# A change to a kernel

A Trainium2 kernel in raw Bass. Each change is traced through the code before it is run; then its result is given, and at the end why.

## The inputs

From the reference program:

~~~python
kernel_name = 'mk_seq_preln_d1_jaxref_r8_a8cc95'
~~~

The reference program's inputs, by name, type and shape:

~~~text
L0_attn_x: float32 [1, 2048, 256]
L0_attn_w_qkv: float32 [384, 256]
L0_attn_w_proj: float32 [256, 256]
L0_attn_q_gain: float32 [16]
L0_ffn_w_router: float32 [256, 8]
L0_ffn_w1: float32 [8, 256, 176]
L0_ffn_w2: float32 [8, 176, 256]
L0_ffn_w3: float32 [8, 256, 176]
L0_ffn_ws1: float32 [256, 352]
L0_ffn_ws2: float32 [352, 256]
L0_ffn_ws3: float32 [256, 352]
~~~

## The kernel

This version passes the check below. Parts that the changes do not touch are left out, as marked.

~~~python
from contextlib import ExitStack
import numpy as np
import concourse.bass as bass
from concourse import mybir
ALU = mybir.AluOpType
ACT = mybir.ActivationFunctionType
AX = mybir.AxisListType.X
F32 = mybir.dt.float32
F32R = mybir.dt.float32r
BF16 = mybir.dt.bfloat16
I32 = mybir.dt.int32
P = 128
T = 2048
D = 256
KD = D // P
NT = T // P
CH = 512
TPC = CH // P
NC = T // CH
NH, NKV, HD = 16, 4, 16
HPG = NH // NKV
QKV = (NH + 2 * NKV) * HD
HS = HPG + 1
SLOT = 64
KR = 3 * HD + 2
PAIRS = HPG // 2
VW = 32
GROUP = 128
E, F, FS = 8, 176, 352
# ... lines 30 to 32 left out
FLAT = NC * SH
TILES = (2 * T - E) // P + E
NYO = 4
SPARE = TILES - 2 * T // P
ROWS = E * T + SPARE * P
PADS = 15
ID, WEIGHT = D, D + 1
ROW = D + 2
RMS_EPS = 1.1920929e-07
LN_EPS = 1e-05
SCALE = HD ** -0.5
SMALL_STEPS = 11
EXP_LOW, EXP_HIGH = -80.0, 70.0
NPB = 4
NSB = 3
LAG = 2
# ... lines 49 to 56 stand in the diff
SHARED_PIECES, EARLY_PIECES, POOL_PIECES = KD + 1, 9, 15
# ... lines 58 to 73 stand in the diff
    1: [("out", 1, 3)], 4: [("out", 0, 0)], 5: [("step", 0, 0)], 6: [("step", 1, 0)], 8: [("step", 2, 0)],
    9: [("step", 3, 0)], 12: [("out", 0, 1)], 14: [("step", 4, 0)], 15: [("step", 5, 0)], 16: [("step", 0, 1)],
    17: [("step", 1, 1)], 18: [("step", 6, 0)], 19: [("step", 2, 1)], 20: [("step", 3, 1)], 22: [("step", 7, 0)],
    24: [("out", 0, 2)], 26: [("step", 4, 1)], 27: [("step", 5, 1)], 28: [("step", 0, 2)], 29: [("step", 1, 2)],
    30: [("step", 6, 1)], 31: [("step", 2, 2)], 32: [("step", 3, 2)], 34: [("step", 7, 1)], 37: [("step", 4, 2)],
}
STEPS = 8
AFTER = {
    (0, 0): [("out", 0, 3), ("step", 5, 2)], (1, 0): [("step", 6, 2), ("step", 0, 3), ("step", 1, 3)],
    (2, 0): [("step", 2, 3)], (2, 1): [("step", 3, 3)], (3, 0): [("step", 7, 2)],
    (5, 0): [("step", 4, 3), ("step", 5, 3)], (6, 0): [("step", 6, 3)], (7, 1): [("step", 7, 3)],
# ... lines 85 to 93 stand in the diff
EXP_AFTER = {1: 2, 6: 3}
LOW_PIECES = {3: range(0, 3), 11: range(3, 5), 23: range(5, EARLY_PIECES)}
def shared_rows(m):
    return P if m < SH - 1 else FS - (SH - 1) * P
def first_col(u):
    j, kt = UNITS[u]
    return max(0, kt - TPC * j) * P
def on_diagonal(u):
    j, kt = UNITS[u]
    return kt >= TPC * j
def build(nc, x, w_qkv, w_proj, q_gain, w_router, w1, w2, w3, ws1, ws2, ws3, rope_cos, rope_sin, out):
    x_t = x.rearrange("a (t p) d -> (a p) t d", p=P)
    out_t = out.rearrange("a (t p) d -> (a p) t d", p=P)
    with ExitStack() as ctx:
        def sb(name, shape, dt, where=ctx):
            return where.enter_context(nc.sbuf_tensor(name, shape, dt))
        def sem(name):
            return ctx.enter_context(nc.semaphore(name))
        ident = sb("ident", [P, P], F32)
# ... lines 113 to 117 left out
        levels = sb("levels", [P, NT], F32)
# ... lines 119 to 146 left out
        qk = sb("qk", [P, 2, PAIRS + 1, T], F32R, attn)
# ... lines 148 to 151 left out
        hid_hi = sb("hid_hi", [P, 2, CH], F32R)
        hid_lo = sb("hid_lo", [P, 2, CH], F32R)
        tail = ExitStack()
        xs_3 = sb("xs_3", [P, 2, TPC, ROW], F32, tail)
# ... lines 156 to 161 left out
        sb("hold_xs_3", [P, 2 * TPC * ROW - 8 * P * KD], F32, last)
        yT_hi = sb("yT_hi", [P, KD, CH], F32R, last)
        yT_lo = sb("yT_lo", [P, KD, CH], F32R, last)
        res = sb("res", [P, TPC, D], F32, last)
        xs_0 = sb("xs_0", [P, 2, TPC, ROW], F32, last)
        cmp_ = sb("cmp_", [P, 2, TPC, E, E], F32, last)
        xs_1 = sb("xs_1", [P, 2, TPC, ROW], F32, last)
        last.close()
        moe = ExitStack()
        xg = sb("xg", [P, NXG, ROW], F32, moe)
# ... lines 172 to 175 left out
        moe.close()
        xs_of = [xs_0, xs_1, xs_0, xs_3]
        sb("hold_parity", [P, (PAIRS + 1) * T], F32)
        prep = ExitStack()
        qkv = sb("qkv", [P, NT, QKV], F32, prep)
# ... lines 181 to 187 stand in the diff
        part1 = sb("part1", [P, QKV * D // P], BF16, prep)
        part2 = sb("part2", [P, QKV * D // P + QKV * D // P // GROUP], BF16, prep)
        xT_hi = sb("xT_hi", [P, 2, KD, CH], F32R, prep)
        xT_lo = sb("xT_lo", [P, 2, KD, CH], F32R, prep)
        tern = sb("tern", [P, 2, 3, D], BF16, prep)
        wload = sb("wload", [P, 2, 3, D], F32, prep)
        wb_proj = sb("wb_proj", [P, 2 * D], BF16, prep)
        cos_sb = sb("cos_sb", [P, NT, HD], F32, prep)
        sin_sb = sb("sin_sb", [P, NT, HD], F32, prep)
        gain = sb("gain", [P, NH], F32, prep)
# ... lines 198 to 203 stand in the diff
        prep.close()
        over_x2 = ExitStack()
        yfin = sb("yfin", [P, NC, 2, TPC, D], F32, over_x2)
        over_x2.close()
        x2T = sb("x2T", [P, NC, 2, KD, CH], F32R)
# ... lines 209 to 215 left out
        x2T_hi, x2T_lo = ([x2T[:, NC - 1 - j, h] for j in range(NC)] for h in range(2))
        ps = ctx.enter_context(nc.psum_tensor("ps", [P, 8, CH], F32))
        O_BANK, X_BANK = 6, 7
        xb = ps[:, X_BANK, :].bitcast(BF16)
        ld_w = [sem("ld_w_qkv"), sem("ld_w_proj")]
        ld_x = [sem(f"ld_x{c}") for c in range(NC)]
# ... lines 222 to 225 left out
        consts = sem("consts")
        small_done = sem("small_done")
# ... lines 228 to 231 left out
        sign_ready = sem("sign_ready")
        tern_ready = sem("tern_ready")
        ternT = sem("ternT")
        wT_ready = sem("wT_ready")
        aff_ready = sem("aff_ready")
        xn_ready = sem("xn_ready")
        xT_psum = sem("xT_psum")
        xT_hi_ready = sem("xT_hi_ready")
# ... lines 240 to 246 stand in the diff
        s_ready = sem("s_ready")
        exp_done = sem("exp_done")
        mask_done = sem("mask_done")
        pv_done = sem("pv_done")
        o_copied = sem("o_copied")
# ... lines 252 to 261 left out
        zeroed = sem("zeroed")
# ... lines 263 to 265 left out
        sent = [sem(f"sent{j}") for j in range(NC)]
# ... lines 267 to 290 left out
        ld_fin = [sem(f"ld_fin{c}") for c in range(NC)]
        fin_ready = sem("fin_ready")
        rows_d = nc.dram_tensor("rows_by_expert", (ROWS, ROW), F32, kind="Internal").ap()
# ... lines 294 to 299 left out
        def line(ap):
            return ap.rearrange("p t h d -> p (t h d)")
# ... lines 302 to 306 left out
        def piece_parts(n):
            buf = stage[:, n % NST, :]
            kind, *at = PIECES[n]
            if kind == "shared":
                k, = at
# ... lines 312 to 316 left out
            if kind == "up":
                w, k, half = at
                es, fs = slice(half * E // 2, (half + 1) * E // 2), slice(w * F, (w + 1) * F)
                return [(buf[:, 0:E // 2 * F].rearrange("p (e f) -> p e f", f=F), w13_hi[:, k, es, fs],
                         w13_lo[:, k, es, fs])]
            h, pair = at
            es = slice(2 * pair, 2 * pair + 2)
# ... lines 324 to 329 left out
        def _(sp):
            sp.dma_start(x_sb[:, 0:TPC, :], x_t[:, 0:TPC, :]).then_inc(ld_x[0], 16)
            sp.dma_start(wload[:, 0, :, :], w_qkv.rearrange("(r p) d -> p r d", p=P)).then_inc(ld_w[0], 16)
            for c in range(1, NC):
                sp.dma_start(x_sb[:, TPC * c:TPC * (c + 1), :], x_t[:, TPC * c:TPC * (c + 1), :]).then_inc(ld_x[c], 16)
            sp.dma_start(gain[:], q_gain.partition_broadcast(P)).then_inc(ld_small, 16)
            sp.dma_start(wr_f[:], w_router.rearrange("(k p) e -> p k e", p=P)).then_inc(ld_small, 16)
# ... lines 337 to 354 stand in the diff
                buf, done = stage[:, n % NST, :], ld_stage[n % NST]
                if kind == "shared":
                    k, = at
                    for w, src in enumerate((ws1, ws3)):
                        sp.dma_start(buf[:, w * FS:(w + 1) * FS], src[k * P:(k + 1) * P, :]).then_inc(done, 16)
                elif kind == "shared down":
                    for m in range(SH):
                        r = shared_rows(m)
                        sp.dma_start(buf[0:r, m * D:(m + 1) * D], ws2[m * P:m * P + r, :]).then_inc(done, 16)
                elif kind == "up":
                    w, k, half = at
                    sp.dma_start(buf[:, 0:E // 2 * F].rearrange("p (e f) -> p e f", f=F),
                                 (w1, w3)[w][half * E // 2:(half + 1) * E // 2, k * P:(k + 1) * P, :].rearrange(
                                     "e d f -> d e f")).then_inc(done, 16)
                else:
                    h, pair = at
                    sp.dma_start(buf[0:FH, 0:2 * D].rearrange("p (e d) -> p e d", d=D),
                                 w2[2 * pair:2 * pair + 2, h * FH:(h + 1) * FH, :].rearrange("e f d -> f e d")
                                 ).then_inc(done, 16)
                if n in RES_AFTER:
                    j = RES_AFTER[n]
                    sp.wait_ge(x_free, step_use(3, j - 1))
                    sp.dma_start(res[:], x_t[:, j * TPC:(j + 1) * TPC, :]).then_inc(ld_res, 16)
            sp.wait_ge(rows_ready, 1)
            for j in range(NC):
                sp.wait_ge(sent[j], 16 * 2 * TPC)
            for i in range(TILES):
                row = nc.sync.value_load(tile_r[0:1, i:i + 1], min_val=0, max_val=ROWS - P)
                if i >= NXG:
                    last_use = i - NXG
                    sp.wait_ge(landed[last_use % NYO], 16 * (last_use // NYO + 1))
                sp.dma_start(xg[:, i % NXG, :], rows_d[bass.ds(row, P), :]).then_inc(ld_xg[i % NXG], 16)
            for b in range(NYO):
                sp.wait_ge(landed[b], 16 * len(range(b, TILES, NYO)))
            for c in range(NC):
                for w in range(2):
                    sp.dma_start(yfin[:, c, w], pair_d[w * T + c * CH:w * T + (c + 1) * CH, :].rearrange(
                        "(t p) d -> p t d", p=P)).then_inc(ld_fin[c], 16)
            for c in range(NC):
                sp.wait_ge(fin_ready, c + 1)
                sp.dma_start(out_t[:, c * TPC:(c + 1) * TPC, :], y_sb[:, c * TPC:(c + 1) * TPC, :]).then_inc(st_out, 16)
            sp.wait_ge(st_out, 16 * NC)
        @block.gpsimd
        def _(pool):
            nc.gpsimd.memset(ident[:], 0.0).then_inc(consts, 1)
            nc.gpsimd.memset(ident_b[:], 0.0).then_inc(consts, 1)
            for t in (below, upto, before_b, ones_b):
# ... lines 402 to 411 stand in the diff
                                        pattern=[[-1, P]], channel_multiplier=1).then_inc(consts, 1)
            for t, keep in ((below, ALU.is_gt), (upto, ALU.is_ge)):
                nc.gpsimd.affine_select(out=t[:], in_=t[:], compare_op=keep, fill=0.0, base=0,
# ... lines 415 to 421 stand in the diff
                pool.wait_ge(consts, numbered + 2)
                nc.gpsimd.tensor_copy(to, ints[:, 0:n]).then_inc(consts, 1)
                pool.wait_ge(consts, numbered + 3)
# ... lines 425 to 430 stand in the diff
                steps["n"] += 1
                ins.then_inc(small_done, 1)
                pool.wait_ge(small_done, steps["n"])
            G = nc.gpsimd
            bound, minus, over = small_w[:, 0, :], small_w[:, 1, :], small_w[:, 2, :]
            small(G.tensor_scalar(bound, gain[:], float(HD), 0.0, ALU.mult, ALU.max))
            small(G.tensor_scalar(minus, gain[:], -float(HD), 0.0, ALU.mult, ALU.max))
# ... lines 438 to 441 left out
            small(G.tensor_tensor(shift[:], over, bound, ALU.subtract))
            small(G.tensor_copy(shift_parts[:, :, 0].bitcast(F32R), shift[:]))
            small(G.tensor_tensor(shift_parts[:, :, 1], shift[:], shift_parts[:, :, 0], ALU.subtract))
            small(G.tensor_copy(wr[:, :, 0, :], wr_f[:]))
            small(G.tensor_tensor(wr[:, :, 1, :], wr_f[:], wr[:, :, 0, :].bitcast(F32), ALU.subtract))
            assert steps["n"] == SMALL_STEPS
            pool.wait_ge(aff_ready, NC)
            for c in range(1, NC):
# ... lines 450 to 453 left out
            def mask(g, u):
                pool.wait_ge(exp_done, NSB + 2 * NU * g + 2 * (u + 1))
                pool.sem_inc(pool_passed, 1)
                c0 = first_col(u)
                t = prob[:, u % NPB, :, c0:c0 + P]
                nc.gpsimd.affine_select(out=t, in_=t, compare_op=ALU.is_ge, fill=0.0, base=0,
                                        pattern=[[0, HPG], [1, P]], channel_multiplier=-1).then_inc(mask_done, 1)
# ... lines 461 to 479 left out
            def send_rows(j, part):
                if part == 0:
                    pool.wait_ge(padded, 16 * (ROWS // (PADS * P)))
# ... lines 483 to 511 left out
            def hidden_low(n):
# ... lines 513 to 516 left out
                nc.gpsimd.tensor_tensor(hid_lo[0:r, n % 2, :], hid[0:r, n % 2, :], hid_hi[0:r, n % 2, :].bitcast(F32),
                                        ALU.subtract).then_inc(hid_lo_ready, 1)
# ... lines 519 to 549 left out
        def _(act):
# ... lines 551 to 556 left out
            def high_part_x(c):
                act.wait_ge(xT_psum, c + 1)
# ... lines 559 to 561 left out
            def take_qkv(c):
                for t in range(TPC * c, TPC * (c + 1)):
                    act.wait_ge(qkv_psum, t + 1)
                    nc.scalar.copy(qkv[:, t, :], ps[:, 4 + t % 3, 0:QKV]).then_inc(qkv_ready, 1)
# ... lines 566 to 573 left out
            act.wait_ge(ternT, 1)
            nc.scalar.copy(wqT[:].rearrange("p k c -> p (k c)"), xb[:, 0:KD * QKV]).then_inc(wT_ready, 1)
# ... lines 576 to 582 left out
            def exps(g, u):
                c0 = first_col(u)
                for hf in range(2):
                    n = 2 * u + hf
                    act.wait_ge(s_ready, 2 * NU * g + n + 1)
                    if hf == 0:
                        act.wait_ge(pv_done, NU * g + u + 1)
# ... lines 590 to 630 left out
            act.wait_ge(pv_done, NPB + NU * NKV)
# ... lines 632 to 678 left out
        def _(dve):
            chain = {"n": 0, "base": 0}
            def link(ins):
                chain["n"] += 1
                ins.then_inc(vseq, 1)
                dve.wait_ge(vseq, chain["base"] + chain["n"])
# ... lines 685 to 687 left out
            def loop_ends(turns, per_turn):
                assert chain["n"] == per_turn, (chain["n"], per_turn)
                chain["base"], chain["n"] = chain["before"] + turns * per_turn, 0
# ... lines 691 to 701 left out
            def round_weights(n, rows):
                dve.wait_ge(ld_w[n], 16)
                wb, _, _ = weight_parts(n, rows * D)
                V.tensor_copy(wb, wload[:, n, 0:rows, :].rearrange("p r d -> p (r d)")).then_inc(wb_ready, 1)
            def group_scales(n, rows):
                gr, size = rows * D // GROUP, rows * D
                _, mag, _ = weight_parts(n, size)
                scale_b = part2[:, size:size + gr]
# ... lines 710 to 713 left out
                link(V.tensor_single_scalar(scale_b, scale_b, FLOOR, ALU.max))
                V.tensor_copy(scale_f, scale_b)
                link(V.tensor_single_scalar(low, scale_b, 257.0 / 512.0, ALU.mult))
            def ternary(n, rows):
# ... lines 718 to 724 stand in the diff
                    c = slice(g * GROUP, (g + 1) * GROUP)
                    ins = V.scalar_tensor_tensor(val[:, c], mag[:, c], low[:, g:g + 1], sign[:, c], ALU.is_gt, ALU.mult)
                link(ins)
                for g in range(gr):
                    c = slice(g * GROUP, (g + 1) * GROUP)
                    ins = V.scalar_tensor_tensor(diff[:, c], val[:, c], scale_f[:, g:g + 1], wb[:, c], ALU.mult,
                                                 ALU.subtract)
                link(ins)
                V.tensor_tensor(wt, wb, diff, ALU.add).then_inc(tern_ready, 1)
# ... lines 734 to 739 left out
            def affine_x(c0, c1):
                t0, t1 = TPC * c0, TPC * c1
                for t in range(t0, t1):
                    ins = V.bn_aggr(mv[:, t, :], stats[:, t, :])
                link(ins)
                rs = rsqrt(t1 - t0, mv[:, t0:t1, 1], 1.0, LN_EPS)
                V.tensor_copy(x_aff[:, 0, t0:t1], rs)
                ins = V.scalar_tensor_tensor(x_aff[:, 1, t0:t1], mv[:, t0:t1, 0], -1.0, rs, ALU.mult, ALU.mult)
                ins.then_inc(aff_ready, c1 - c0)
            def low_part_x(c):
                dve.wait_ge(xT_hi_ready, c + 1)
                b = 2 * (c % 2)
                V.tensor_tensor(xT_lo[:, c % 2], ps[:, b:b + 2, :], xT_hi[:, c % 2].bitcast(F32), ALU.subtract
                                ).then_inc(xT_lo_ready, 1)
# ... lines 754 to 757 left out
            ternary(0, QKV // P)
            low_part_x(0)
            statistics_x(1, NC)
            affine_x(1, NC)
            half = HD // 2
            def norm_qk(g, t0, t1):
                nt = t1 - t0
                q = qkv[:, t0:t1, bass.ds(g * HPG * HD, HPG * HD)].rearrange("p t (h d) -> p t h d", d=HD)
                k = qkv[:, t0:t1, bass.ds(g * HD + NH * HD, HD)]
                a, b = wk_a[:, t0:t1], wk_b[:, t0:t1]
                V.tensor_tensor(a[:, :, 0:HPG, :], q, q, ALU.mult)
                link(V.tensor_tensor(a[:, :, HPG, :], k, k, ALU.mult))
                n = nt * HS
                link(V.tensor_reduce(sm[:, 4, 0:n], a.rearrange("p t h d -> p (t h) d"), AX, ALU.add))
                rs = rsqrt(n, sm[:, 4, 0:n], 1.0 / HD, RMS_EPS).rearrange("p (t h) -> p t h", h=HS)
                gq = gain[:, bass.ds(g * HPG, HPG)].unsqueeze(1).broadcast_to([P, nt, HPG])
                link(V.tensor_tensor(rs[:, :, 0:HPG], rs[:, :, 0:HPG], gq, ALU.mult))
                V.tensor_tensor(b[:, :, 0:HPG, :], q, rs[:, :, 0:HPG].unsqueeze(3).broadcast_to([P, nt, HPG, HD]),
                                ALU.mult)
                link(V.tensor_tensor(b[:, :, HPG, :], k, rs[:, :, HPG:HS].broadcast_to([P, nt, HD]), ALU.mult))
            def rotate(t0, t1):
                nt = t1 - t0
                a, b, c = wk_a[:, t0:t1], wk_b[:, t0:t1], wk_c[:, t0:t1]
                flat = lambda ap: ap.rearrange("p t h d -> p (t h d)")
                cos = cos_sb[:, t0:t1].unsqueeze(2).broadcast_to([P, nt, HS, HD])
                V.tensor_tensor(a, b, cos, ALU.mult)
                for to, frm in ((0, half), (half, 0)):
                    sin = sin_sb[:, t0:t1, to:to + half].unsqueeze(2).broadcast_to([P, nt, HS, half])
# ... lines 786 to 821 stand in the diff
                              ).then_inc(v_ready, 1)
            def copy_output(g, j):
                dve.wait_ge(pv_done, NPB + NU * g + LAST_OF[j] + 1)
                V.tensor_copy(o_sb[:], ps[:, O_BANK, :]).then_inc(o_copied, 1)
            def take_output(g, j):
                next_use()
                o = ps[:, X_BANK, :].rearrange("p (t h d) -> p t h d", t=TPC, h=HPG)
                link(V.reciprocal(rec[:], o[:, :, :, HD]))
                for t in range(TPC):
                    ins = V.tensor_tensor(
                        y_sb[:, TPC * j + t, bass.ds(g * HPG * HD, HPG * HD)].rearrange("p (h d) -> p h d", d=HD),
                        o[:, t, :, 0:HD], rec[:, t, :].unsqueeze(2).broadcast_to([P, HPG, HD]), ALU.mult)
                ins.then_inc(x_free, 1)
            def output(g, j):
                copy_output(g, j)
# ... lines 837 to 883 stand in the diff
                take_output(g - 1, NC - 1)
                output(g, 0)
# ... lines 886 to 897 stand in the diff
            def high_piece(n):
                dve.wait_ge(ld_stage[n % NST], staged(n))
                for src, hi, _ in piece_parts(n):
                    ins = V.tensor_copy(hi, src)
# ... lines 902 to 904 left out
            RMS, LN = slice(TPC, 2 * TPC), slice(0, TPC)
            def row_stats(j, where):
                if where is RMS:
                    dve.wait_ge(x_free, X_LAST + ORDER.index(("out", 0, j)) + 1)
# ... lines 909 to 919 left out
            def next_bank():
                next_use()
                return bank_of(xuse["base"] + xuse["n"])
            def low_part(n, j):
                bank = next_bank()
                if n < 2:
                    dve.wait_ge(yT_hi_ready, 2 * j + n + 1)
                    hi, lo = yT_hi[:, n, :], yT_lo[:, n, :]
                else:
                    dve.wait_ge(x2T_hi_ready, 2 * j + n - 3)
                    hi, lo = x2T_hi[j][:, n - 4, :], x2T_lo[j][:, n - 4, :]
                V.tensor_tensor(lo, ps[:, bank, :], hi.bitcast(F32), ALU.subtract).then_inc(x_free, 1)
            def add_residual(n, j):
# ... lines 933 to 935 left out
                t0 = 2 * (n - 2)
# ... lines 937 to 939 left out
                if n == 3:
                    link(ins)
                    dve.sem_inc(x_free, 1)
                else:
                    ins.then_inc(x_free, 1)
# ... lines 945 to 952 left out
            def logits(j):
# ... lines 954 to 956 left out
                dve.sem_inc(x_free, 1)
                dve.sem_inc(logit_ready, 1)
# ... lines 959 to 980 left out
            def place(j):
                bank = next_bank()
                got = ps[:, bank, 0:(TPC + 1) * E].rearrange("p (t e) -> p t e", e=E)
                at = sc[:, 3]
# ... lines 985 to 991 left out
                dve.sem_inc(x_free, 1)
            def list_tiles():
# ... lines 994 to 1004 left out
                past = wide[:, 0:TILES * E].rearrange("p (i e) -> p i e", e=E)
# ... lines 1006 to 1162 left out
        def _(pe):
            M = nc.tensor.matmul
            pe.sem_inc(exp_done, NSB)
            pe.sem_inc(pv_done, NPB)
            pe.sem_inc(o_copied, 1)
            pe.wait_ge(consts, CONSTS)
            def turn_ternary(n, rows):
                pe.wait_ge(tern_ready, n + 1)
                for k in range(KD):
                    for r in range(rows):
                        o = (k * rows + r) * P
                        ins = nc.tensor.transpose(xb[:, o:o + P], tern[:, n, r, k * P:(k + 1) * P], ident_b[:])
                return ins
            def turn_x(c):
                pe.wait_ge(xn_ready, c + 1)
                if c >= 2:
                    pe.wait_ge(xT_lo_ready, c - 1)
                for k in range(KD):
                    for t in range(TPC):
                        ins = nc.tensor.transpose(ps[:, 2 * (c % 2) + k, t * P:(t + 1) * P],
                                                  x_sb[:, TPC * c + t, k * P:(k + 1) * P], ident[:])
                ins.then_inc(xT_psum, 1)
            def project(c):
                pe.wait_ge(xT_hi_ready, c + 1)
                pe.wait_ge(xT_lo_ready, c + 1)
                if c == 0:
                    pe.wait_ge(wT_ready, 1)
                for t in range(TPC * c, TPC * (c + 1)):
                    if t >= 3:
                        pe.wait_ge(qkv_ready, t - 2)
                    n = 0
                    for part in (xT_hi, xT_lo):
                        for k in range(KD):
                            o = (t % TPC) * P
                            ins = M(ps[:, 4 + t % 3, 0:QKV], part[:, c % 2, k, o:o + P], wqT[:, k, :],
# ... lines 1198 to 1229 stand in the diff
                for hf in range(2):
# ... lines 1231 to 1236 stand in the diff
                                qk[rows, par, hf, j * CH + c0:(j + 1) * CH], start=True, stop=True,
                                tile_position=(SLOT * h, 0))
                    ins.then_inc(s_ready, 1)
            diagonal = [u for u in range(NU) if on_diagonal(u)]
            def times_values(g, u):
                j, kt = UNITS[u]
# ... lines 1243 to 1245 left out
                if kt == 0:
                    pe.wait_ge(o_copied, NC * g + j + 1)
                if on_diagonal(u):
                    pe.wait_ge(mask_done, len(diagonal) * g + diagonal.index(u) + 1)
                else:
                    pe.wait_ge(exp_done, NSB + 2 * NU * g + 2 * (u + 1))
                for h in range(HPG):
                    ins = M(ps[VW * h:VW * (h + 1), O_BANK, c0:CH], v_sb[:, kt, :], prob[:, u % NPB, h, c0:CH],
                            start=(kt == 0), stop=(u == LAST_OF[j]), skip_group_check=True,
                            tile_position=(0, VW * h))
                ins.then_inc(pv_done, 1)
            def turn_output(g, j):
                pe.wait_ge(o_copied, NC * g + j + 2)
                next_use()
                for t in range(TPC):
                    ins = nc.tensor.transpose(ps[:, X_BANK, t * P:(t + 1) * P], o_sb[:, t * P:(t + 1) * P], ident[:])
# ... lines 1262 to 1266 left out
            def step(n, j):
# ... lines 1268 to 1271 left out
                pe.wait_ge(x_free, use - (2 if use > X_LAST + len(ORDER) - uses(AFTER) + 1 else 1))
                if n in (0, 1):
                    if n == 0:
                        pe.wait_ge(x_free, X_LAST + ORDER.index(("out", 0, j)) + 1)
                    turn_half(bank, y_sb[:, TPC * j:TPC * (j + 1), :], n)
                elif n in (2, 3):
                    if n == 2:
                        pe.wait_ge(x_free, step_use(1, j))
# ... lines 1280 to 1291 left out
                elif n == 6:
                    pe.wait_ge(x_free, step_use(5, j))
                    for t in range(TPC):
                        i = 0
                        for part in (x2T_hi[j], x2T_lo[j]):
                            for k in range(KD):
                                o = t * 2 * E
                                ins = M(ps[:, bank, o:o + 2 * E], part[:, k, t * P:(t + 1) * P],
# ... lines 1300 to 1302 left out
                else:
# ... lines 1304 to 1306 left out
                    for t in range(TPC):
                        n_after = TPC - t
                        ins = M(ps[:, bank, (t + 1) * E:(TPC + 1) * E].rearrange("p (t e) -> p t e", e=E), ones_b[:],
                                sel_b[:, t, :].unsqueeze(1).broadcast_to([P, n_after, E]), start=False,
                                stop=(t == TPC - 1), skip_group_check=True)
                    ins.then_inc(x_full, 1)
            def exchange(g, schedule, q, parts_next):
                for kind, *args in schedule.get(q, ()):
                    if kind == "out":
# ... lines 1316 to 1325 stand in the diff
                        turn_ternary(1, D // P).then_inc(x_full, 1)
                    else:
                        step(*args)
            def attend(g, schedule, following, parts_next=None):
# ... lines 1330 to 1347 stand in the diff
            assert xuse["n"] == X_MID
            for g in range(1, NKV - 1):
                xuse["base"], xuse["n"] = X_MID + (g - 1) * uses(MID_GROUP), 0
                attend(g, MID_GROUP, True, NC + 1 + g)
                assert xuse["n"] == uses(MID_GROUP)
            xuse["base"], xuse["n"] = X_LAST, 0
            attend(NKV - 1, LAST_GROUP, False)
            assert xuse["n"] == uses(LAST_GROUP)
            def up(n):
                j, m = divmod(n, SH)
                r = shared_rows(m)
                if m == 0:
                    pe.wait_ge(x2T_hi_ready, 2 * j + 2)
                    pe.wait_ge(x_free, step_use(5, j))
# ... lines 1362 to 1394 left out
            pe.wait_ge(exp_done, NSB + 2 * NU * NKV)
# ... lines 1396 to 1426 left out
            def tile_down(i, e):
                if i == 0:
                    pe.wait_ge(evicted, NC)
# ... lines 1430 to 1468 left out
def kernel(**inputs):
# ... lines 1470 to 1472 left out
    arrays, args = {}, {}
    def give(name, a):
        a = np.ascontiguousarray(a)
        arrays[f"in_{name}"] = a
        args[name] = nc.dram_tensor(f"in_{name}", a.shape, mybir.dt.from_np(a.dtype), kind="ExternalInput").ap()
# ... lines 1478 to 1482 left out
    args["out"] = nc.dram_tensor("out", (1, T, D), F32, kind="ExternalOutput").ap()
# ... lines 1484 to 1486 left out
~~~

## The check

Each version is built for the chip and then run in the instruction-level simulator with its race detector on. The run must end, and the outputs must be finite and agree with the reference within bounds. A version can fail by a data race, a semaphore race, a deadlock, NaN or inf, wrong values, a read of memory that it has not written, or a refusal by the build. The simulator fills memory that was never written with NaN and refuses most reads of bytes that still belong to an earlier tile.

## Change 1, to the kernel above

~~~diff
--- before.py
+++ after.py
@@ -49,8 +49,9 @@
 UNITS = [(j, kt) for j in range(NC) for kt in range(TPC * (j + 1))]
 NU = len(UNITS)
 LAST_OF = [max(u for u, (c, _) in enumerate(UNITS) if c == j) for j in range(NC)]
-RPC = 3
-ROUNDS = RPC * NC
+ROUNDS = NC
+QKD = HS * HD
+QK_MOVES = [3 * HPG + 6 + (HPG if c == 0 else 0) for c in range(NC)]
 PIECES = [("shared", k) for k in range(KD)] + [("shared down",)]
 PIECES += [("up", w, k, half) for w in range(2) for k in range(KD) for half in range(2)]
 PIECES += [("down", h, pair) for h in range(2) for pair in range(E // 2)]
@@ -58,16 +59,12 @@
 PIECE_COLS = 3 * D
 NST = 2
 RES_AFTER = {4: 1, 7: 2, 8: 3}
-CONSTS = 25
+CONSTS = 23
 NXG = 8
-NEXT_ROUNDS = {26 + r: [("round", 1, r)] for r in range(ROUNDS - 2)}
-NEXT_ROUNDS[NU - 1] = [("round", 1, r) for r in (ROUNDS - 2, ROUNDS - 1)]
+NEXT_ROUNDS = {28 + 2 * r: [("round", 1, r)] for r in range(ROUNDS)}
 FIRST_GROUP = {
-    0: [("round", 0, 3)], 1: [("round", 0, 4), ("round", 0, 5)], 4: [("out", 0, 0)],
-    8: [("round", 0, 6), ("round", 0, 7)], 9: [("round", 0, 8)], 12: [("out", 0, 1)],
-    15: [("round", 0, 9)], 16: [("round", 0, 10)], 17: [("round", 0, 11)], 24: [("out", 0, 2)],
-    **{31 + r: [("round", 1, r)] for r in range(ROUNDS - 4)},
-    NU - 1: [("weights",)] + [("round", 1, r) for r in range(ROUNDS - 4, ROUNDS)],
+    0: [("round", 0, 1)], 4: [("out", 0, 0)], 8: [("round", 0, 2)], 12: [("out", 0, 1)], 16: [("round", 0, 3)],
+    24: [("out", 0, 2)], **{30 + 2 * r: [("round", 1, r)] for r in range(ROUNDS)}, NU - 1: [("weights",)],
 }
 MID_GROUP = {1: [("out", 1, 3)], 4: [("out", 0, 0)], 12: [("out", 0, 1)], 24: [("out", 0, 2)], **NEXT_ROUNDS}
 LAST_GROUP = {
@@ -85,9 +82,15 @@
 }
 def uses(schedule):
     return sum(len(v) for v in schedule.values())
-X_FIRST = RPC
+X_FIRST = 1
 X_MID = X_FIRST + uses(FIRST_GROUP)
 X_LAST = X_MID + (NKV - 2) * uses(MID_GROUP)
+def round_use(g, c):
+    if g == 0 and c == 0:
+        return 1
+    schedule, base = (FIRST_GROUP, X_FIRST) if g < 2 else (MID_GROUP, X_MID + (g - 2) * uses(MID_GROUP))
+    before = [v for u in sorted(schedule) for v in schedule[u]]
+    return base + before.index(("round", min(g, 1), c)) + 1
 ORDER = [v for u in sorted(LAST_GROUP) for v in LAST_GROUP[u]] + [v for u in sorted(AFTER) for v in AFTER[u]]
 LATE_PIECE_AT = {1: 9, 2: 10, 3: 11, 4: 12, 5: 13, 6: 14, 8: 15, 9: 16, 11: 17, 12: 18}
 EXP_AT = {19: 0, 31: 1}
@@ -181,7 +184,7 @@
         over = ExitStack()
         x_sb = sb("x_sb", [P, NT, D], F32, over)
         over.close()
-        stack = sb("stack", [P, NT, 2 * (PAIRS + 1), SLOT], F32, prep)
+        qT = sb("qT", [P, 2, T], F32R, prep)
         wk_a = sb("wk_a", [P, NT, HS, HD], F32, prep)
         wk_b = sb("wk_b", [P, NT, HS, HD], F32, prep)
         wk_c = sb("wk_c", [P, NT, HS, HD], F32, prep)
@@ -198,6 +201,7 @@
         shift = sb("shift", [P, NH], F32, prep)
         small_w = sb("small_w", [P, 3, NH], F32, prep)
         shift_parts = sb("shift_parts", [P, NH, 2], F32, prep)
+        shT = sb("shT", [2 * NH, P], F32R, prep)
         wqT = sb("wqT", [P, KD, QKV], F32R, prep)
         pads = sb("pads", [P, 1, ROW], F32, prep)
         pad_ids = sb("pad_ids", [P, ROWS // P, 1], I32, prep)
@@ -240,7 +244,11 @@
         xT_lo_ready = sem("xT_lo_ready")
         qkv_psum = sem("qkv_psum")
         qkv_ready = sem("qkv_ready")
-        stack_ready = sem("stack_ready")
+        rot_ready = sem("rot_ready")
+        shift_psum = sem("shift_psum")
+        shift_ready = sem("shift_ready")
+        ones_ready = sem("ones_ready")
+        ld_qk = [sem(f"ld_qk{c}") for c in range(NC)]
         x_full = sem("x_full")
         x_free = sem("x_free")
         v_ready = sem("v_ready")
@@ -337,18 +345,57 @@
             sp.dma_start(cos_sb[:], rope_cos.rearrange("(t p) d -> p t d", p=P)).then_inc(ld_small, 16)
             sp.dma_start(sin_sb[:], rope_sin.rearrange("(t p) d -> p t d", p=P)).then_inc(ld_small, 16)
             sp.dma_start(wload[:, 1, 0:2, :], w_proj.rearrange("(r p) d -> p r d", p=P)).then_inc(ld_w[1], 16)
+            sp.wait_ge(ones_ready, 2)
+            sp.wait_ge(shift_ready, 1)
+            qk_f, qT_f, shT_f = (t[:].bitcast(F32) for t in (qk, qT, shT))
+            def move(g, c):
+                sp.wait_ge(x_free, round_use(g, c))
+                par, cs = (g + 1) % 2, slice(c * CH, (c + 1) * CH)
+                for hf in range(2):
+                    for h in range(2):
+                        head, at = 2 * hf + h, SLOT * h
+                        for part, n in ((0, 0), (1, 1), (0, 2)):
+                            sp.dma_start(qk_f[at + n * HD:at + (n + 1) * HD, par, hf, cs],
+                                         qT_f[head * HD:(head + 1) * HD, part, cs]).then_inc(ld_qk[c], 16)
+                for h in range(2):
+                    for part, n in ((0, 0), (0, 1), (1, 2)):
+                        at = SLOT * h + n * HD
+                        sp.dma_start(qk_f[at:at + HD, par, PAIRS, cs], qT_f[HPG * HD:QKD, part, cs]).then_inc(ld_qk[c], 16)
+                if c == 0:
+                    for hf in range(2):
+                        for h in range(2):
+                            row = 2 * (g * HPG + 2 * hf + h)
+                            at = SLOT * h + 3 * HD
+                            sp.dma_start(qk_f[at:at + 2, par, hf, :].rearrange("p (a c) -> p a c", c=P),
+                                         shT_f[row:row + 2, :].unsqueeze(1).broadcast_to([2, T // P, P])
+                                         ).then_inc(ld_qk[c], 16)
+            def clear_rows(b0, b1):
+                for b in range(b0, b1):
+                    sp.dma_start(rows_d[b * PADS * P:(b + 1) * PADS * P, :].rearrange("(k p) c -> p k c", p=P),
+                                 pads[:].broadcast_to([P, PADS, ROW])).then_inc(zeroed, 16)
+            blocks = ROWS // (PADS * P)
+            for c in range(NC):
+                move(0, c)
             sp.wait_ge(consts, CONSTS)
-            for b in range(ROWS // (PADS * P)):
-                sp.dma_start(rows_d[b * PADS * P:(b + 1) * PADS * P, :].rearrange("(k p) c -> p k c", p=P),
-                             pads[:].broadcast_to([P, PADS, ROW])).then_inc(zeroed, 16)
-            sp.wait_ge(zeroed, 16 * (ROWS // (PADS * P)))
-            for b in range(ROWS // (PADS * P)):
+            clear_rows(0, 3)
+            for c in range(NC):
+                move(1, c)
+            sp.wait_ge(s_ready, 2 * NU)
+            clear_rows(3, blocks)
+            for c in range(NC):
+                move(2, c)
+            sp.wait_ge(zeroed, 16 * blocks)
+            for b in range(blocks):
                 sp.dma_start(rows_d[b * PADS * P:(b + 1) * PADS * P, ID:ID + 1].rearrange("(k p) c -> p k c", p=P),
                              pad_ids[:, b * PADS:(b + 1) * PADS, :].bitcast(F32),
                              allow_slow_non_contiguous=True).then_inc(padded, 16)
+            for c in range(NC):
+                move(3, c)
             sp.wait_ge(s_ready, 2 * NU * (NKV - 1))
             sp.dma_start(res[:], x_t[:, 0:TPC, :]).then_inc(ld_res, 16)
             sp.wait_ge(x_free, X_LAST)
+            for c in range(NC):
+                sp.wait_ge(ld_qk[c], 16 * QK_MOVES[c] * NKV)
             for n, (kind, *at) in enumerate(PIECES):
                 if n >= NST:
                     sp.wait_ge(piece_done, n - NST + 1)
@@ -402,10 +449,7 @@
                 nc.gpsimd.memset(t[:], 1.0).then_inc(consts, 1)
             for t in (v_sb, sel_b, pads):
                 nc.gpsimd.memset(t[:], 0.0).then_inc(consts, 1)
-            past = NT * D // (2 * (PAIRS + 1) * SLOT)
-            nc.gpsimd.memset(stack[:, past, HPG:, KR:SLOT], 0.0).then_inc(consts, 1)
-            nc.gpsimd.memset(stack[:, past + 1:, :, KR:SLOT], 0.0).then_inc(consts, 1)
-            pool.wait_ge(consts, 11)
+            pool.wait_ge(consts, 9)
             nc.gpsimd.memset(v_sb[:, :, HD:HD + 1], 1.0).then_inc(consts, 1)
             for t in (ident, ident_b):
                 nc.gpsimd.affine_select(out=t[:], in_=t[:], compare_op=ALU.not_equal, fill=1.0, base=0,
@@ -415,7 +459,7 @@
                                         pattern=[[1, E], [-1, E]], channel_multiplier=0).then_inc(consts, 1)
             nc.gpsimd.affine_select(out=before_b[:], in_=before_b[:], compare_op=ALU.is_gt, fill=0.0, base=0,
                                     pattern=[[1, P]], channel_multiplier=-1).then_inc(consts, 1)
-            numbered = 17
+            numbered = 15
             nc.gpsimd.iota(pad_ids[:, :, 0], pattern=[[P, ROWS // P]], base=2 * T, channel_multiplier=1).then_inc(consts, 1)
             for to, n, step in ((levels[:], NT, P), (numbers[:], TILES, 1), (bases[:], E, T)):
                 nc.gpsimd.iota(ints[:, 0:n], pattern=[[step, n]], base=0, channel_multiplier=0).then_inc(consts, 1)
@@ -425,6 +469,8 @@
                 numbered += 2
             assert numbered == CONSTS - 2
             nc.gpsimd.tensor_copy(reach[:], bases[:]).then_inc(consts, 1)
+            for par in range(2):
+                nc.gpsimd.memset(qk[:, par, PAIRS, :].bitcast(F32), 1.0).then_inc(ones_ready, 1)
             pool.wait_ge(ld_small, 64)
             steps = {"n": 0}
             def small(ins):
@@ -718,7 +764,7 @@
                 gr, size = rows * D // GROUP, rows * D
                 wb, mag, sign = weight_parts(n, size)
                 wt = tern[:, n, 0:rows, :].rearrange("p r d -> p (r d)")
-                val, diff = line(wk_b[:])[:, 0:size], part2[:, 0:size]
+                val, diff = line(wk_c[:])[:, 0:size], part2[:, 0:size]
                 low, scale_f = sm[:, 2, 0:gr], sm[:, 1, 0:gr]
                 dve.wait_ge(sign_ready, 2 * n + 2)
                 for g in range(gr):
@@ -786,36 +832,18 @@
                     ins = V.tensor_tensor(c[:, :, :, to:to + half], b[:, :, :, frm:frm + half], sin, ALU.mult)
                 link(ins)
                 link(V.tensor_tensor(flat(b), flat(a), flat(c), ALU.add))
-            def split(g, t0, t1):
-                nt = t1 - t0
-                q, k = wk_b[:, t0:t1, 0:HPG, :], wk_b[:, t0:t1, HPG, :]
-                to = stack[:, t0:t1]
-                if isinstance(g, int) and g == 0:
-                    dve.wait_ge(xT_psum, 2 if t0 == 0 else NC)
-                    V.memset(to[:, :, HPG:, KR - 2:KR], 1.0)
-                V.tensor_copy(to[:, :, 0:HPG, 0:HD].bitcast(F32R), q)
-                for d in range(2):
-                    ins = V.tensor_copy(
-                        to[:, :, HPG + d, 0:2 * HD].bitcast(F32R).rearrange("p t (a c) -> p t a c", c=HD),
-                        k.unsqueeze(2).broadcast_to([P, nt, 2, HD]))
-                link(ins)
-                V.tensor_copy(to[:, :, 0:HPG, 2 * HD:3 * HD], to[:, :, 0:HPG, 0:HD])
-                V.tensor_tensor(to[:, :, 0:HPG, HD:2 * HD], q, to[:, :, 0:HPG, 0:HD], ALU.subtract)
-                for d in range(2):
-                    V.tensor_tensor(to[:, :, HPG + d, 2 * HD:3 * HD], k, to[:, :, HPG + d, 0:HD], ALU.subtract)
-                s = shift_parts[:, bass.ds(g * HPG, HPG), :].unsqueeze(1).broadcast_to([P, nt, HPG, 2])
-                V.tensor_copy(to[:, :, 0:HPG, KR - 2:KR], s).then_inc(stack_ready, 1)
+                dve.sem_inc(rot_ready, 1)
             xuse = {"base": 0, "n": 0}
             def next_use():
                 xuse["n"] += 1
                 dve.wait_ge(x_full, xuse["base"] + xuse["n"])
-            def take_rounds(par, r0, r1):
-                for r in range(r0, r1):
-                    next_use()
-                    c, i = r // RPC, r % RPC
-                    to = slice(c * CH, (c + 1) * CH)
-                    V.tensor_copy(qk[:, bass.ds(par, 1), i, to].rearrange("p a c -> p (a c)"),
-                                  ps[:, X_BANK, :]).then_inc(x_free, 1)
+            def take_round(g, c):
+                next_use()
+                if not (isinstance(g, int) and g == 0):
+                    dve.wait_ge(ld_qk[c], 16 * QK_MOVES[c] * g)
+                hi, lo = (qT[0:QKD, part, c * CH:(c + 1) * CH] for part in range(2))
+                link(V.tensor_copy(hi, ps[0:QKD, X_BANK, :]))
+                V.tensor_tensor(lo, ps[0:QKD, X_BANK, :], hi.bitcast(F32), ALU.subtract).then_inc(x_free, 1)
             def values(g):
                 dve.wait_ge(pv_done, NPB + NU * g)
                 V.tensor_copy(v_sb[:, :, 0:HD], qkv[:, :, bass.ds(g * HD + (NH + NKV) * HD, HD)]
@@ -837,47 +865,40 @@
                 take_output(g, j)
             dve.wait_ge(consts, CONSTS)
             dve.wait_ge(ld_small, 64)
+            dve.wait_ge(shift_psum, 1)
+            V.tensor_copy(shT[:], ps[0:2 * NH, X_BANK, 0:P]).then_inc(shift_ready, 1)
             dve.wait_ge(qkv_ready, TPC)
             norm_qk(0, 0, TPC)
+            rotate(0, TPC)
             low_part_x(1)
+            take_round(0, 0)
             low_part_x(2)
-            round_weights(1, D // P)
-            rotate(0, TPC)
-            dve.wait_ge(small_done, SMALL_STEPS)
-            split(0, 0, TPC)
-            low_part_x(3)
             dve.wait_ge(qkv_ready, 2 * TPC)
             norm_qk(0, TPC, 2 * TPC)
-            take_rounds(1, 0, RPC)
+            low_part_x(3)
+            round_weights(1, D // P)
+            rotate(TPC, 2 * TPC)
             dve.wait_ge(qkv_ready, NT)
             values(0)
             for c in range(1, NC):
-                if c == 1:
-                    rotate(TPC * c, TPC * (c + 1))
-                split(0, TPC * c, TPC * (c + 1))
-                take_rounds(1, RPC * c, RPC * (c + 1))
-                if c == 1:
-                    norm_qk(0, 2 * TPC, 3 * TPC)
-                    output(0, 0)
-                if c == 2:
-                    norm_qk(0, 3 * TPC, NT)
-                    output(0, 1)
+                take_round(0, c)
                 if c < NC - 1:
+                    norm_qk(0, TPC * (c + 1), TPC * (c + 2))
+                    output(0, c - 1)
                     rotate(TPC * (c + 1), TPC * (c + 2))
             norm_qk(1, 0, NT)
             output(0, NC - 2)
             rotate(0, NT)
-            split(1, 0, NT)
             group_scales(1, D // P)
             ternary(1, D // P)
-            take_rounds(0, 0, ROUNDS - 4)
+            for c in range(NC):
+                take_round(1, c)
             copy_output(0, NC - 1)
             values(1)
             next_use()
             V.tensor_copy(wpT[:].rearrange("p k c -> p (k c)"), xb[:, 0:KD * D]).then_inc(x_free, 1)
-            take_rounds(0, ROUNDS - 4, ROUNDS)
             assert xuse["n"] == X_MID, xuse
-            PER_GROUP = 23
+            PER_GROUP = 26
             with dve.Fori(1, NKV - 1) as g:
                 looped(g - 1, PER_GROUP)
                 xuse["base"], xuse["n"] = X_MID + (g - 1) * uses(MID_GROUP), 0
@@ -886,12 +907,11 @@
                 norm_qk(g + 1, 0, NT)
                 output(g, 1)
                 rotate(0, NT)
-                split(g + 1, 0, NT)
                 output(g, 2)
-                take_rounds(g % 2, 0, ROUNDS - 2)
+                for c in range(NC):
+                    take_round(g + 1, c)
                 copy_output(g, NC - 1)
                 values(g + 1)
-                take_rounds(g % 2, ROUNDS - 2, ROUNDS)
                 assert xuse["n"] == uses(MID_GROUP)
                 loop_ends(NKV - 2, PER_GROUP)
             xuse["base"], xuse["n"] = X_LAST, 0
@@ -1198,32 +1218,35 @@
                                     start=(n == 0), stop=(n == 2 * KD - 1))
                             n += 1
                     ins.then_inc(qkv_psum, 1)
-            turn_x(0)
-            turn_ternary(0, QKV // P).then_inc(ternT, 1)
-            project(0)
-            turn_x(1)
-            for c in range(1, NC):
-                if c + 1 < NC:
-                    turn_x(c + 1)
-                project(c)
-            pe.wait_ge(qkv_ready, NT)
             xuse = {"base": 0, "n": 0}
             def next_use():
                 pe.wait_ge(x_free, xuse["base"] + xuse["n"])
                 xuse["n"] += 1
-            def turn_round(r, parts):
-                pe.wait_ge(stack_ready, parts)
-                if not (isinstance(xuse["base"], int) and xuse["base"] + xuse["n"] == 0):
+            def turn_round(c, parts):
+                pe.wait_ge(rot_ready, parts)
+                if isinstance(xuse["base"], int) and xuse["base"] + xuse["n"] == 0:
+                    pe.wait_ge(shift_ready, 1)
+                    xuse["n"] += 1
+                else:
                     next_use()
-                else:
-                    xuse["n"] += 1
-                    pe.wait_ge(wT_ready, 1)
-                c, i = r // RPC, r % RPC
                 for t in range(TPC):
-                    ins = nc.tensor.transpose(ps[:, X_BANK, t * P:(t + 1) * P],
-                                              stack[:, TPC * c + t, 2 * i:2 * i + 2, :].rearrange("p s c -> p (s c)"),
-                                              ident[:])
+                    ins = nc.tensor.transpose(ps[0:QKD, X_BANK, t * P:(t + 1) * P],
+                                              wk_b[:, TPC * c + t, :, :].rearrange("p h d -> p (h d)"), ident[:])
                 ins.then_inc(x_full, 1)
+            turn_x(0)
+            turn_ternary(0, QKV // P).then_inc(ternT, 1)
+            project(0)
+            pe.wait_ge(small_done, SMALL_STEPS)
+            nc.tensor.transpose(ps[0:2 * NH, X_BANK, 0:P], shift_parts[:].rearrange("p h a -> p (h a)"), ident[:]
+                                ).then_inc(shift_psum, 1)
+            turn_x(1)
+            turn_x(2)
+            turn_round(0, 1)
+            project(1)
+            turn_x(3)
+            project(2)
+            project(3)
+            pe.wait_ge(qkv_ready, NT)
             def scores(g, u, par):
                 j, kt = UNITS[u]
                 c0 = first_col(u)
@@ -1231,6 +1254,8 @@
                     n = 2 * u + hf
                     prev = n - NSB if n >= NSB else [q - 2 * NU for q in range(2 * NU) if q % NSB == n][-1]
                     pe.wait_ge(exp_done, NSB + 2 * NU * g + prev + 1)
+                    if hf == 0 and kt == 0:
+                        pe.wait_ge(ld_qk[j], 16 * QK_MOVES[j] * (g + 1))
                     for h in range(2):
                         rows = slice(SLOT * h, SLOT * h + KR)
                         ins = M(ps[:, 2 * (n % NSB) + h, c0:CH], qk[rows, par, PAIRS, kt * P:(kt + 1) * P],
@@ -1316,10 +1341,8 @@
                         turn_output(g - args[0], args[1])
                     elif kind == "round" and args[0] == 1:
                         turn_round(args[1], parts_next)
-                        if args[1] == RPC - 1:
-                            xuse["first chunk"] = xuse["n"]
                     elif kind == "round":
-                        turn_round(args[1], 1 + args[1] // RPC)
+                        turn_round(args[1], 1 + args[1])
                     elif kind == "weights":
                         pe.wait_ge(tern_ready, 2)
                         next_use()
@@ -1330,18 +1353,11 @@
                 for q in range(NU):
                     u = q + LAG
                     if u < NU:
-                        if isinstance(g, int) and g == 0 and UNITS[u][1] == 0 and UNITS[u][0] > 0:
-                            pe.wait_ge(x_free, xuse["base"] + xuse["n"])
                         scores(g, u, (g + 1) % 2)
                     elif following:
-                        if u == NU:
-                            pe.wait_ge(x_free, xuse["base"] + xuse["first chunk"])
                         scores(g + 1, u - NU, g % 2)
                     times_values(g, q)
                     exchange(g, schedule, q, parts_next)
-            for r in range(RPC):
-                turn_round(r, 1)
-            pe.wait_ge(x_free, RPC)
             for u in range(LAG):
                 scores(0, u, 1)
             attend(0, FIRST_GROUP, True, NC + 1)
~~~

### Trace

1. The hunks, in order.
   - Constants: RPC goes; ROUNDS = NC, QKD = 80, QK_MOVES = [22, 18, 18, 18], CONSTS 23, new schedules.
   - `round_use`, X_FIRST = 1.
   - SBUF: `stack` becomes `qT` [P,2,T]; `shT` [32,128] is new.
   - Semaphores: `rot_ready`, `shift_psum`, `shift_ready`, `ones_ready`, `ld_qk[c]`.
   - SP: `move(g, c)` fills `qk` from `qT` by DMA; `clear_rows` is split up.
   - Pool: the two `stack` memsets go; two memsets of `qk[:, par, PAIRS, :]` to 1.0 come.
   - DVE: `val` sits in `wk_c`; `split` goes; `take_round` writes hi and lo into `qT`; PER_GROUP is 26.
   - PE: a shift transpose, one `turn_round` per chunk reading `wk_b`, and a wait on `ld_qk[j]` in `scores`.

2. Constant counts. The memsets are ident, ident_b, four masks, v_sb, sel_b and pads: 9, matching `pool.wait_ge(consts, 9)`. Two removed increments take 17 to 15 and 25 to 23. Loop links: 23, minus one in `split`, plus four in `take_round`, is 26. QK_MOVES: 2·2·3 = 12 head moves, 6 key moves, 4 shift moves when c == 0, so 22 and 18. All agree.

3. Rows of `qk`. For a query, slot n=0 is hi, n=1 lo, n=2 hi; for the key it is hi, hi, lo. The products are qh·kh, ql·kh and qh·kl, as before. Rows 48 and 49 hold the shift parts against the key rows of 1.0. `shift_parts` flattened is index 2·head + part, so `row = 2 * (g * HPG + 2 * hf + h)` is right. Every gain partition is a broadcast copy, so repeating 128 columns 16 times is right too.

4. Does `qT` overwrite live `x_sb`? Both start at the same byte and both are 16384 bytes. `take_round(0, 0)` writes bytes 0..2047 and 8192..10239, which are x tiles 0, 1, 8 and 9; the last two belong to chunk 2. PE issues `turn_x(2)` before `turn_round(0, 1)`, and matmuls complete in order, as the Trainium skill states in its TensorE page. The first `x_full` therefore covers those reads. Chunk 1 writes tiles 2, 3, 10, 11; chunks 2 and 3 reach tiles 12..15, all after `turn_x(3)`. Closed.

5. X_BANK at the start. `turn_ternary(0)` writes it; `project(0)` waits `wT_ready`; only then comes the shift transpose. DVE copies it to `shT` after `shift_psum`, and the first `turn_round` waits `shift_ready`. There is no bank conflict.

6. Start-up cycle question. PE: turn_x(1), turn_x(2) with `xT_lo_ready` 1, round with `rot_ready` 1, project(1). DVE: shift copy, `qkv_ready` 4, norm, rotate, low_part_x(1), take_round. Rotation needs only project(0). PE waits `small_done` 11; Pool reaches it after `ld_small` 64, which SP issues before its new waits. `low_part_x(2)` reuses buffer 0 after `qkv_ready` 4; `low_part_x(3)` reuses buffer 1 after `qkv_ready` 8. No cycle appears.

7. Order of X_BANK uses. PE: round(0,1), out 0, round 2, out 1, round 3, out 2, four rounds at q = 30, 32, 34, 36, weights at 39. DVE: take_round 1, output 0, take_round 2, output 1, take_round 3, output 2, four take_rounds, weights. They match. In the middle groups out(1,3), out 0, 1, 2, then rounds match as well. `rot_ready` is 4 after group 0, 5 for group 1, 6 for group 2: the waits NC+1 and NC+1+g.

8. Could `wk_b` be overwritten while PE transposes it? `norm_qk(1, 0, NT)` comes after `take_round(0, 3)`, so those transposes have completed. `ternary(1)` runs between rotate and the rounds of group 1, and `val` now goes to `wk_c`, dead since the linked add. Where `weight_parts` puts `sign` and `mag` is left out.

9. `ld_qk[c]` counting. `move(g, c)` waits `x_free` at `round_use(g, c)`, and `take_round(g, c)` has first waited `16 * QK_MOVES[c] * g`. So every DMA of generation g-1 has landed before generation g adds anything. The DMA page of the Trainium skill warns that sharing a semaphore between DMAs in flight lets later increments fill an earlier count; here each wait is for the full total of all moves issued. That same wait closes reuse of `qT`.

10. Reuse of `qk` parities. move(2) writes par 1, read by group 0: SP waits `s_ready` 2·NU. move(3) writes par 0, read by group 1: its `x_free` value comes after an `x_full` that PE raises at q = 28 of group 2, later than all group 1 scores. move(1) targets a fresh parity after `ones_ready` 2. `scores` waits `ld_qk[j]` at kt = 0, j ascending, so key chunks below j have been waited for; the shift rows came with `ld_qk[0]`.

11. SP progress. move(0,·), clears 0..2, move(1,·), `s_ready` 80, clears, move(2,·), `zeroed` 144, padding, move(3,·). Scores of group 1 need only move(1), already issued before the `s_ready` wait. No wait leads back.

12. Late overlay. Prep starts with `qkv`, 24576 bytes, so `qT` is 24576..40959. `x2T` is 32768 bytes from the same base, and chunk j=0 sits at index 3, bytes 24576..32767, over `qT` part 0. Its hi half covers columns of chunks 0 and 1; its lo half covers chunks 2 and 3. Could `low_part(5, 0)` write while move(3, 3) still reads? PE waits `ld_qk[3]` of group 3 only at u = 24, q = 22, while step(5,0) is at q = 15. SP however waits all `ld_qk[c]` totals before issuing any weight piece, and `high_piece` waits `ld_stage`. LOW_PIECES puts pieces 0..2 at 3, ahead of q = 15, which would carry the order. The lines calling these are left out; the printed constants point to order.

13. `pads` and `pad_ids` move down by 7680 bytes (8192 freed, 512 added). What later covers them is in lines 209 to 215, left out; no printed line shows an overlap.

14. Legality. The moves use F32 bitcasts on both sides, so no cast on the SP queue. `shT` and `qT` sources start at any partition, which a DMA may do. Destination partitions are in dim 0; the zero step is only in the source. The transpose output [80,128] stays inside one bank. Space shrinks.

15. Weighing. No printed line gives a certain fault. The riskiest new access is `x2T` over `qT` part 0 against move(3,·), closed by `sp.wait_ge(ld_qk[c], 16 * QK_MOVES[c] * NKV)` ahead of the pieces; next is `qT` over `x_sb`, closed by `turn_x(2)` before `turn_round(0, 1)`. The forecast is a pass, with some doubt left by the hidden overlays.

Verdict before the run: it passes the check (chance of passing: 72 in 100).

### Result

The version passed the check. It also gave the right result on a Trainium2 chip.

## Why change 1 passed

A near version failed with a data race:

~~~text
RaceCondition: Single-core race (core 0)
READ(wk_b) without proper synchronization with prior op WRITE(wk_b) which is DVE instruction #228, but this READ is only synchronized with DVE instructions through #222.
Prior Instruction I-3206 : DVE TensorScalarPtr wait:S[sign_ready]>=4 out=[dt.float32@wk_b_set:[[1280, 128], [1, 128]]] in=[dt.float32@wload_set:[[1536, 128], [1, 128]], dt.float32@sm_set+160:[[400, 128], [1, 1]], dt.float32@wload_set+768:[[1536, 128], [1, 128]]] op0=AluOpType.is_gt reverse0=False op1=AluOpType.mult reverse1=False apply_transpose=False is_tensor_scalar_addr=False is_scalar_tensor_tensor=True is_tensor_tensor_scan=False negate_second_output=False 
[cut]
~~~

From that version to this one:

~~~diff
--- before.py
+++ after.py
@@ -765,5 +765,5 @@
                 wb, mag, sign = weight_parts(n, size)
                 wt = tern[:, n, 0:rows, :].rearrange("p r d -> p (r d)")
-                val, diff = line(wk_b[:])[:, 0:size], part2[:, 0:size]
+                val, diff = line(wk_c[:])[:, 0:size], part2[:, 0:size]
                 low, scale_f = sm[:, 2, 0:gr], sm[:, 1, 0:gr]
                 dve.wait_ge(sign_ready, 2 * n + 2)
~~~

The change lets PE read `wk_b` directly: `turn_round` waits for `rot_ready` and transposes `wk_b[:, TPC * c + t, :, :]`. In group 1's preparation DVE raises `rot_ready` to 5 at the end of `rotate(0, NT)` and goes straight on to `group_scales` and `ternary(1, D // P)`. PE may transpose meanwhile, and no wait holds `ternary` back until those reads end.

The line that keeps this right is `val, diff = line(wk_c[:])[:, 0:size], part2[:, 0:size]`. `wk_c` was last read by the linked add that ends `rotate`, and PE never reads it in the printed code.

The near version had `wk_b` there. Its message names a DVE write with `wait:S[sign_ready]>=4`, which is `2 * n + 2` for n = 1, so `ternary(1)`. The write goes to `wk_b` with op0 `is_gt`, the first `scalar_tensor_tensor`. The read is ordered only after DVE instruction #222, and the write is #228. The reader is cut; likely it is a group 1 transpose released by `rot_ready`.

The rule comes from the message and the code: a signal covers only writes before it, so a buffer handed over must stay unwritten until its reader reports back. Here that report is `x_full`, which `take_round` awaits only after `ternary`.

The trace in hindsight. The forecast was right. Step 8 decided it: it asked whether `wk_b` could be overwritten during the transposes, placed `ternary(1)` before the DVE takes the rounds, and closed on `val` in `wk_c`. The recounts agree: 26 links, 9 blocks and `zeroed` 144, 7680 bytes, `x_sb` tiles 8 and 9.

Step 15 ranked `x2T` over `qT` and `qT` over `x_sb` above the `wk_b` site, where the near version broke. Steps 8, 12 and 13 rested partly on left-out lines: `weight_parts`, the calls that handle the pieces, and what later covers `pads`. The simulator pass settles those for this version under the checker. The correct chip result shows no harm in the chip run.

To carry over. When a staging copy is removed and another engine starts to read a work buffer directly, list every later use of that buffer as scratch. Check that each such write waits for the reader's completion, not merely for its own turn after the ready signal.
